# A change to a kernel

A Trainium2 kernel in raw Bass. Each change is traced through the code before it is run; then its result is given, and at the end why.

## The inputs

From the reference program:

~~~python
kernel_name = 'mk_flamingo_gated_d1_seqx_r2_81eb84'
~~~

The reference program's inputs, by name, type and shape:

~~~text
x: float32 [8, 512, 512]
ctx_1024: float32 [8, 512, 512]
g_xattn: float32 [1]
g_ffn: float32 [1]
L0_xattn_Wq_c: float32 [512, 512]
L0_xattn_bq_c: float32 [512]
L0_xattn_Wk_s: float32 [512, 512]
L0_xattn_bk_s: float32 [512]
L0_xattn_Wv_s: float32 [512, 512]
L0_xattn_bv_s: float32 [512]
L0_xattn_Wq_s: float32 [512, 512]
L0_xattn_bq_s: float32 [512]
L0_xattn_Wk_c: float32 [512, 512]
L0_xattn_bk_c: float32 [512]
L0_xattn_Wv_c: float32 [512, 512]
L0_xattn_bv_c: float32 [512]
L0_xattn_Wg: float32 [512, 1024]
L0_xattn_bg: float32 [512]
L0_ffn_router_w: float32 [512, 8]
L0_ffn_router_b: float32 [8]
L0_ffn_expert_w: float32 [8, 512, 512]
L0_ffn_expert_b: float32 [8, 512]
~~~

## The kernel

This version passes the check below. Parts that the changes do not touch are left out, as marked.

~~~python
from contextlib import ExitStack
import concourse.bass as bass
from concourse import mybir
from concourse.alu_op_type import AluOpType as ALU
F32 = mybir.dt.float32
F32R = mybir.dt.float32r
BF16 = mybir.dt.bfloat16
I32 = mybir.dt.int32
ACT = mybir.ActivationFunctionType
AX = mybir.AxisListType.X
P = 128
B, L, H, E = 8, 512, 512, 8
C = H // P
T = L // P
N = B * L
SCALE = float(H) ** -0.5
EPS = 1e-5
HI, LO = 0, 1
PASSES = ((HI, HI), (HI, LO), (LO, HI))
TILES = (N + E * (P - 1)) // P
SLOTS = E * N + TILES * P
EARLY = 20
ROWS, NORMED, PAIR, BIAS, BANK, OUT = 6, 3, 3, 7, 4, 4
LOADS = 4
SP_LOADS = 4
FIRST_LATE = 14
FILLS = 5
LINE = 16
# ... lines 29 to 35 stand in the diff
    def __init__(self, sync, scalar, vector, gpsimd, tensor):
# ... lines 37 to 39 left out
def gated_attention_and_experts(nc, x, ctx_in, g_xattn, g_ffn, Wq_c, bq_c, Wk_s, bk_s, bv_s,
# ... lines 41 to 45 left out
    x1_dram = nc.dram_tensor("x1_rows", (N + 1, ROWX), F32, kind="Internal").ap()
    x1_early = nc.dram_tensor("x1_rows_early", (N - L, ROWX), F32, kind="Internal").ap()
    list_dram = nc.dram_tensor("token_lists", (SLOTS, LINE), I32, kind="Internal").ap()
    with ExitStack() as top:
        def sb(name, shape, dt=F32):
            return top.enter_context(nc.sbuf_tensor(name, shape, dt))
# ... lines 52 to 54 left out
        k.arena = sb("arena", [P, 9, 2, C, H], F32R)
# ... lines 56 to 58 left out
        k.u_row = sb("u_row", [P, 2, H])
        k.u_const = sb("u_const", [P, 2])
# ... lines 61 to 69 left out
        k.tile_no = sb("tile_no", [P, TILES])
# ... lines 71 to 76 stand in the diff
        with nc.sbuf_tensor("pairs_as_f32", [P, 2, 2 * C * L], F32) as pairs_as_f32:
            k.pairs_as_f32 = pairs_as_f32
        k.mm_bank, k.tr_bank, k.u_bank = (
            [top.enter_context(nc.psum_tensor(f"{name}{i}", [P, 512], F32)) for i in range(n)]
            for name, n in (("mm", 2), ("tr", 2), ("u", C)))
        weights = weights_part(nc, top, k, x1_dram, list_dram,
                               dict(Wq_c=Wq_c, bq_c=bq_c, Wk_s=Wk_s, bk_s=bk_s, bv_s=bv_s, Wq_s=Wq_s,
                                        bq_s=bq_s, Wk_c=Wk_c, bk_c=bk_c, bv_c=bv_c, bg=bg, g_xattn=g_xattn,
# ... lines 85 to 91 stand in the diff
            @block.sync
            def _(sp):
                attention.sync(sp, weights.sync(sp), experts.sync(sp))
            @block.scalar
            def _(act):
# ... lines 97 to 106 left out
def product(pe, bank, lhsT, rhs, start=True, stop=True, before=lambda c: None):
    n = 0
    for c in range(C):
        before(c)
        for a, b in PASSES:
            last = pe.matmul(bank, lhsT(a, c), rhs(b, c), start=start and n == 0,
                             stop=stop and n == C * len(PASSES) - 1)
            n += 1
    return last
# ... lines 116 to 128 stand in the diff
    digits = [int(x) for x in name[len(kind):]]
# ... lines 130 to 137 stand in the diff
    def on_desk(n, rows=P):
        place[0] += n
        return desk[0:rows, HI].rearrange("p c h -> p (c h)")[:, place[0] - n:place[0]]
    folded = [[desk[:, LO, 2 * d + i] for i in range(2)] for d in range(2)]
    b_rows, b_cols, ones = on_desk(P, 7 * C), on_desk(4 * C), on_desk(P)
    b_product, b_const = on_desk(2 * C), on_desk(2)
    g_raw, zeros = on_desk(2), on_desk(ROWX // LINE, LINE)
# ... lines 145 to 163 stand in the diff
    VECTORS = ("bk_s", "bq_c", "bk_c", "bq_s", "bv_s", "bv_c", "bg")
# ... lines 165 to 170 stand in the diff
                sp.dma_start(raw[0][i][:, c], w[name][c * P:(c + 1) * P, :]).then_inc(raw_loaded[c], 16)
        def load_second():
            for i, name in enumerate(("Wq_s", "Wk_c")):
                sp.dma_start(raw[1][i], w[name].rearrange("(c p) h -> p c h", p=P)).then_inc(raw_loaded_2, 16)
        def load_small():
# ... lines 176 to 182 left out
            sp.dma_start(x1_dram[N:N + 1, :].rearrange("o (p n) -> (o p) n", p=LINE), zeros).then_inc(small_loaded, 16)
        return load_first, load_second, load_small
    def scalar(act):
        def load_vectors(first, end):
# ... lines 187 to 193 stand in the diff
                act.wait_ge(b_tr, 1)
                act.activation(b_cols, b_bank[:, 0:4 * C], ACT.Copy)
                act.activation(k.bv_col[:].rearrange("p d c -> p (d c)"), b_bank[:, 4 * C:6 * C], ACT.Copy)
                act.activation(k.bg_half[:], b_bank[:, 6 * C:7 * C], ACT.Copy, scale=0.5).then_inc(b_ready, 1)
            elif kind == "W":
                if d == 0:
                    act.wait_ge(raw_loaded[i], 32)
                elif i == 0:
                    act.wait_ge(raw_loaded_2, 32)
                for n in range(2):
# ... lines 204 to 225 stand in the diff
                    act.wait_ge(fold_read, 3)
                    act.wait_ge(router_split, 2 * PARTS - 1)
                act.wait_ge(group_mm, evicted[0])
                act.activation(arena[:, A_X + d, HI, i], bank[i][:], ACT.Copy).then_inc(group_hi, 1)
# ... lines 230 to 233 left out
        def lists_filled():
            act.wait_ge(drams_filled, 16 * FILLS)
        return run, fill_lists, lists_filled
    def gpsimd(pool):
        done = [0]
        def then(ins):
            done[0] += 1
            ins.then_inc(pool_chain, 1)
            pool.wait_ge(pool_chain, done[0])
# ... lines 243 to 255 left out
        then(pool.iota(list_i, pattern=[[N, E]], base=0, channel_multiplier=0))
        pool.tensor_copy(k.rank_of_e[:], rank_i)
        pool.tensor_copy(k.tile_no[:], tile_i)
# ... lines 259 to 280 stand in the diff
        return run, lists_filled
    def vector(dve):
        links = [0]
        def then(ins):
            links[0] += 1
            ins.then_inc(dve_links, 1)
            dve.wait_ge(dve_links, links[0])
# ... lines 288 to 297 left out
        def run(step):
            kind, _, d, i = step
            if kind == "BC":
                dve.wait_ge(b_ready, 1)
                by_direction = b_cols.rearrange("p (d i c) -> p d i c", d=2, i=2)
# ... lines 303 to 318 stand in the diff
                    dve.tensor_tensor(pair[d][n][:, LO, i], raw[d][n][:, i], f32(pair[d][n][:, HI, i]),
                                      ALU.subtract).then_inc(nat_lo, 1)
            elif kind == "SM":
                dve.wait_ge(scalars_ready, 1)
                split_router()
            elif kind == "FOLD":
                dve.wait_ge(fold_mm, i + 1)
# ... lines 326 to 333 stand in the diff
                dve.wait_ge(group_hi, C * d + i + 1)
                dve.tensor_tensor(arena[:, A_X + d, LO, i], bank[i][:], f32(arena[:, A_X + d, HI, i]),
                                  ALU.subtract).then_inc(group_lo, 1)
        return run
    def tensor(pe):
# ... lines 339 to 349 left out
        def run(step):
# ... lines 351 to 357 left out
            elif kind == "AD":
                first_matrix(i, range(C // 2, C))
            elif kind == "A":
# ... lines 361 to 383 stand in the diff
            elif kind == "WARM":
                pe.wait_ge(consts, 1)
                for n in range(WARM):
# ... lines 387 to 393 stand in the diff
def steps_of_a_batch(first, last):
    def one(kind, rel, d, i):
        return [(kind, rel, d, i)]
    cur = lambda kind, d, i: one(kind, 0, d, i)
    prev = (lambda kind, i: one(kind, -1, 0, i)) if not first else (lambda kind, i: [])
    nxt = (lambda kind, i: one(kind, 1, 0, i)) if not last else (lambda kind, i: [])
# ... lines 400 to 410 stand in the diff
        s += cur("Q", 0, 3) + prev("BS", 1) + prev("M", 2) + prev("M", 3) + prev("NM", 0) + prev("NM", 1)
        s += cur("S", 0, 0) + cur("S", 0, 1) + prev("MX", 2)
        s += cur("S", 0, 2) + prev("MX", 3) + cur("S", 0, 3) + cur("NP", 0, 3)
    opened = (lambda names: [step_of(name) for name in names.split()]) if first else (lambda names: [])
# ... lines 415 to 435 stand in the diff
    fetch = (lambda *ks: [("EL", 0, 0, n) for n in ks]) if last else (lambda *ks: [])
    s += cur("V", 1, 3) + fetch(4, 5) + nxt("XN", 2) + nxt("XT", 1) + cur("PT", 1, 3) + cur("U", 1, 2)
    s += nxt("CT", 2) + nxt("XS", 3) + prev("ID", 0) + nxt("XD", 2) + nxt("XT", 2) + nxt("XN", 3)
# ... lines 439 to 464 left out
EXPERT_ORDER = (A_X, WV_S, A_C, CT, XT, WV_C, PAIRS, WG_C)
def attention_part(nc, scope, top, k, x_rows, c_rows, ctx_columns, x1_dram, x1_early, list_dram, expert_w,
                   late_weights, weights):
    arena, ident, ones_bf, before_bf = k.arena, k.ident, k.ones_bf, k.before_bf
    u_row, u_const, c_col, bv_col = k.u_row, k.u_const, k.c_col, k.bv_col
# ... lines 470 to 476 stand in the diff
        return top.enter_context(nc.semaphore(name))
    q_pair = sb("q_pair", [P, 2, C, L], F32R)
# ... lines 479 to 485 stand in the diff
    row_next = sb("row_next", [P, 2, T])
    bn_1 = sb("bn_1", [P, 6])
    stats_flat = sb("stats", [P, 4 * T + LINE - 4])
# ... lines 489 to 498 left out
    l_best = sb("l_best", [P, T])
# ... lines 500 to 506 stand in the diff
        return (normed, diff)[i % 2][:, 0:H // 2].bitcast(BF16).rearrange("p (c t) -> p c t", c=C)
    mm_bank, tr_bank, u_bank = k.mm_bank, k.tr_bank, k.u_bank
# ... lines 509 to 514 left out
    wt_loaded, wt_hi, wt_lo = [sem(f"wt_loaded{i}") for i in range(C)], sem("wt_hi"), sem("wt_lo")
    ex_loaded, ex_hi, ex_lo = [sem(f"ex_loaded{i}") for i in range(E + 1)], sem("ex_hi"), sem("ex_lo")
    q_hi, v_hi, u_hi, pt_hi, ct_hi, xt_hi = (sem(n) for n in ("q_hi", "v_hi", "u_hi", "pt_hi", "ct_hi", "xt_hi"))
    q_lo, v_lo, u_lo, pt_lo, ct_lo, xt_lo = (sem(n) for n in ("q_lo", "v_lo", "u_lo", "pt_lo", "ct_lo", "xt_lo"))
    neg_top_ready, exp_done, probs_ready = sem("neg_top_ready"), sem("exp_done"), sem("probs_ready")
    tanh_done, kept_ready, nd_ready, nd_used, mix_done = (
        sem(n) for n in ("tanh_done", "kept_ready", "nd_ready", "nd_used", "mix_done"))
    nt_first, nt_rest, nt_second, nt_third = (sem(n) for n in ("nt_first", "nt_rest", "nt_second", "nt_third"))
    x1_done, x1_stats, normed_ready = sem("x1_done"), sem("x1_stats"), sem("normed_ready")
    x_scaled, x1_scaled = sem("x_scaled"), sem("x1_scaled")
    x_stats, x_normed, x_dotted, c_dotted = sem("x_stats"), sem("x_normed"), sem("x_dotted"), sem("c_dotted")
    shifted, l_exp_done, one_hot_ready, ranks_read, slots_ready, gate_ready = (
        sem(n) for n in ("shifted", "l_exp_done", "one_hot_ready", "ranks_read", "slots_ready", "gate_ready"))
# ... lines 528 to 538 left out
    def per_dir(b, d, i):
        return 8 * b + 4 * d + i + 1
    def per_batch(b, i):
        return 4 * b + i + 1
    def per_slot(b, t):
        return 2 * b + t // 2 + 1
    def tile(i):
        return slice(i * P, (i + 1) * P)
# ... lines 547 to 553 left out
    def x_of(b, t):
        if isinstance(b, int) and b == 0:
            return k.pairs_as_f32[:, 1, t * H:(t + 1) * H]
# ... lines 557 to 569 stand in the diff
        else:
            engine.wait_ge(in_loaded[place_of("X", b, t)], loads_of("X", b, t))
    def x_stat_of(b, t):
        if isinstance(b, int) and b == 0:
            return weights.first_stats[:, t]
        return mv_x[:, t % 2]
# ... lines 576 to 587 left out
        place = EXPERT_ORDER[n]
        if place in (A_X, A_C, CT):
            engine.wait_ge(q_mm, per_dir(B - 1, 0 if place == A_X else 1, C - 1))
        elif place in (WV_S, WV_C, XT):
# ... lines 592 to 596 left out
        rows = expert_w[place - 1].rearrange("(c p) d -> p c d", p=P)
# ... lines 598 to 601 left out
        kind, rel, d, i = step
# ... lines 603 to 606 left out
        return tr_bank[0 if kind in ("PT", "RK") else 1]
# ... lines 608 to 627 left out
        kind, rel, d, i = step
# ... lines 629 to 636 left out
        elif kind in ("G", "GS"):
# ... lines 638 to 646 left out
    def sync(sp, weights_run, experts_run):
# ... lines 648 to 670 left out
        def store_x1(b, t, last=False):
# ... lines 672 to 675 left out
        def store_stats(b, last=False):
# ... lines 677 to 690 left out
        def load_columns_of_c(b, first=False):
            if first:
# ... lines 693 to 713 stand in the diff
                after_c(b - 1, 0)
# ... lines 715 to 751 left out
            sp.sem_inc(in_loaded[buf], inc)
# ... lines 753 to 767 stand in the diff
        load_rest_of_x(1)
# ... lines 769 to 803 left out
    def tensor(pe, weights_run, experts_run):
# ... lines 805 to 825 left out
        def run(b, steps):
            here = turn[0]
            for step in steps:
                kind, rel, d, i = step
# ... lines 830 to 833 left out
                    bank = gate_bank[i]
# ... lines 835 to 860 stand in the diff
                    if i == 0 and d == 1:
# ... lines 862 to 908 left out
                elif kind == "LG":
# ... lines 910 to 913 left out
                    for c in range(C):
                        for part in range(PARTS):
                            n = PARTS - part
                            last = pe.matmul(bank[:, 0:n * E], part_of_rows(i, part)[:, c],
                                             router_parts[:, c, 0:n].rearrange("p n e -> p (n e)"),
# ... lines 919 to 926 stand in the diff
# ... lines 927 to 948 left out
    def scalar(act, weights_run, experts_run):
        banks = Banks()
        run_weights, fill_lists, lists_filled = weights_run
        def run(b, steps, first=False):
            for kind, rel, d, i in steps:
                bb = b + rel
                bank = banks.take((kind, rel, d, i))
# ... lines 956 to 962 stand in the diff
                    act.wait_ge(v_mm, per_dir(b, d, i))
                    act.activation(v_pair[:, i % 2, HI], bank[:], ACT.Copy).then_inc(v_hi, 1)
# ... lines 965 to 973 left out
                elif kind == "U" and i == T - 1:
                    to = c2s_pair if d == 0 else q_pair
                    for m in range(C):
                        act.wait_ge(u_mm, per_dir(b, d, m))
                        act.activation(to[:, HI, m], u_bank[m][:], ACT.Identity,
                                       bias=bv_col[:, d, m:m + 1]).then_inc(u_hi, 1)
                elif kind == "KC":
# ... lines 981 to 987 stand in the diff
                        if not first:
# ... lines 989 to 992 left out
                elif kind in ("G", "GS"):
                    act.wait_ge(g_mm, per_batch(b, i))
                    act.activation(probs[:, i], bank[:], ACT.Tanh, bias=bg_half[:, i:i + 1],
                                   scale=0.5).then_inc(tanh_done, 1)
                elif kind == "XT":
                    act.wait_ge(xt_tr, per_batch(bb, i))
                    act.activation(arena[:, XT, HI, :, tile(i)], bank[:].rearrange("p (c t) -> p c t", c=C),
                                   ACT.Copy).then_inc(xt_hi, 1)
                elif kind == "CT":
# ... lines 1002 to 1022 stand in the diff
                                   scale=stat[:, 2:3]).then_inc(x_normed, 1)
                elif kind == "NM":
                    act.wait_ge(x1_scaled, per_batch(bb, i))
                    if i > 1:
                        act.wait_ge(lg_mm, per_batch(bb, i) - 2)
                    act.activation((normed, diff)[i % 2][:], x1_of(bb, i), ACT.Identity, bias=stats[:, i, 1:2],
                                   scale=stats[:, i, 2:3]).then_inc(normed_ready, 1)
# ... lines 1030 to 1059 left out
    def vector(dve, weights_run, experts_run):
        banks = Banks()
        chain = {"base": 0, "n": 0}
        def then(ins):
            chain["n"] += 1
            ins.then_inc(dve_chain, 1)
            dve.wait_ge(dve_chain, chain["base"] + chain["n"])
# ... lines 1067 to 1074 left out
        def low(to, bank, hi, bias=None):
# ... lines 1076 to 1078 left out
        def run(b, steps, here_first=False):
            for kind, rel, d, i in steps:
# ... lines 1081 to 1088 stand in the diff
                    dve.wait_ge(v_hi, per_dir(b, d, i))
                    low(v_pair[:, i % 2, LO], bank[:], v_pair[:, i % 2, HI]).then_inc(v_lo, 1)
# ... lines 1091 to 1133 left out
                elif kind == "WT":
                    dve.wait_ge(wt_hi, i + 1)
                    low(arena[:, LATE[i // C], LO, i % C], late_raw(i),
                        arena[:, LATE[i // C], HI, i % C]).then_inc(wt_lo, 1)
                elif kind == "XS":
                    x_is_loaded(dve, bb, i)
# ... lines 1140 to 1147 stand in the diff
                                             scalar=u_const[:, 0:1], op0=ALU.mult, op1=ALU.add,
                                             accum_out=row_next[:, 0, i:i + 1]).then_inc(x_dotted, 1)
                    dve.wait_ge(x_dotted, per_batch(bb, i))
# ... lines 1151 to 1187 left out
                elif kind == "EX":
                    e, c = expert_chunk(i)
# ... lines 1190 to 1197 stand in the diff
                    experts_run(kind, i)
                elif kind == "RT":
# ... lines 1200 to 1241 left out
    def gpsimd(pool, weights_run, experts_run):
        chain = {"base": 0, "n": 0}
        def then(ins):
            chain["n"] += 1
            ins.then_inc(pool_chain, 1)
            await_count(pool, waits_passed, pool_chain, chain["base"] + chain["n"])
        def deviation(stat):
            mean, var, rstd = stat[:, 0:1], stat[:, 1:2], stat[:, 2:3]
            then(pool.tensor_scalar(rstd, var, EPS, None, ALU.add))
            then(pool.tensor_tensor(rstd, rstd, minus_half[:], ALU.pow))
            return pool.tensor_scalar(var, mean, rstd, -1.0, ALU.mult, ALU.mult)
        def scatter_list(t):
            pool.indirect_dma_start(
                out=list_dram, out_offset=bass.IndirectOffsetOnAxis(ap=slot_i[:, t:t + 1], axis=0),
                in_=token_ids[:, t:t + LINE], in_offset=None).then_inc(listed, 16)
        def run(b, steps, after=False):
            for kind, rel, d, i in steps:
# ... lines 1259 to 1265 stand in the diff
                elif kind == "RK":
# ... lines 1267 to 1279 left out
        run_weights, lists_filled = weights_run
# ... lines 1281 to 1296 left out
    part = Part(sync, scalar, vector, gpsimd, tensor)
    part.listed, part.ex_lo = listed, ex_lo
    part.x1_stored, part.stats_stored = x1_stored, stats_stored
    part.x1_copied, part.stats_copied = x1_copied, stats_copied
    part.tiles_read = (xt_tr, x_dotted, c_dotted)
    part.m_tr, part.probs = m_tr, probs
    part.gc_mm, part.g_mm, part.tanh_done, part.nd_used = gc_mm, g_mm, tanh_done, nd_used
    part.q_pair, part.c2s_pair = (pair[:].rearrange("p a c l -> p (a c l)") for pair in (q_pair, c2s_pair))
    part.slot_of_gs = slot_of_gs
    part.mm_bank, part.u_bank = mm_bank, u_bank
# ... lines 1307 to 1311 left out
    weights = k.arena[:, 1:1 + E]
    def sem(name):
        return top.enter_context(nc.semaphore(name))
    place = [0]
# ... lines 1316 to 1328 left out
    q, c2s, slot = k.pairs_as_f32[:, 0], k.pairs_as_f32[:, 1], attention.slot_of_gs
# ... lines 1330 to 1332 left out
    normed = [c2s[:, 2 * H:3 * H], c2s[:, 3 * H:4 * H], q[:, 4 * H:5 * H]]
# ... lines 1334 to 1337 left out
    tr_bank, y_bank = attention.mm_bank, attention.u_bank
# ... lines 1339 to 1344 left out
        sem(n) for n in ("rows_normed", "rows_transposed", "rows_hi", "rows_lo", "expert_mm", "bias_added", "y_ready"))
# ... lines 1346 to 1468 left out
        def then(ins):
            links[0] += 1
            ins.then_inc(chain_s, 1)
            dve.wait_ge(chain_s, links[0])
# ... lines 1473 to 1606 left out
        args.append(nc.dram_tensor(name, a.shape, _mybir.dt.from_np(a.dtype), kind="ExternalInput").ap())
# ... lines 1608 to 1611 left out
~~~

## The check

Each version is built for the chip and then run in the instruction-level simulator with its race detector on. The run must end, and the outputs must be finite and agree with the reference within bounds. A version can fail by a data race, a semaphore race, a deadlock, NaN or inf, wrong values, a read of memory that it has not written, or a refusal by the build. The simulator fills memory that was never written with NaN and refuses most reads of bytes that still belong to an earlier tile.

## Change 1, to the kernel above

~~~diff
--- before.py
+++ after.py
@@ -29,7 +29,7 @@
 ROWX = H + LINE
 PARTS = 3
 WG_S, A_X, A_C, CT, XT, WV_S, WV_C, WG_C, PAIRS = range(9)
-LATE = (WG_C, WV_S, WV_C, WG_S)
+LATE = (WV_S, WV_C, WG_C, WG_S)
 class Shared:
     pass
 class Part:
@@ -71,6 +71,7 @@
         k.minus_half = sb("minus_half", [P, 1])
         k.token_ids = sb("token_ids", [P, T + LINE - 1], I32)
         k.in_tile = sb("in_tile", [P, 3, ROWX])
+        k.x1_tile = sb("x1_tile", [P, 2, H])
         k.junk = sb("junk", [P, H], BF16)
         k.bn_x = sb("bn_x", [P, 6])
         k.mv_x = sb("mv_x", [P, 2, 3])
@@ -85,7 +86,7 @@
                                         g_ffn=g_ffn, router_w=router_w, router_b=router_b))
         with ExitStack() as scope:
             attention = attention_part(nc, scope, top, k, x_rows, c_rows, ctx_columns, x1_dram, x1_early, list_dram,
-                                       expert_w, (Wg_columns[0:H, :], Wv_s_columns, Wv_c_columns,
+                                       expert_w, (Wv_s_columns, Wv_c_columns, Wg_columns[0:H, :],
                                                   Wg_columns[H:2 * H, :]), weights)
         experts = experts_part(nc, top, k, x1_dram, x1_early, list_dram, out_rows, expert_b, attention)
         with nc.Block(no_gpsimd_drain=True) as block:
@@ -116,13 +117,12 @@
 def await_count(engine, carrier, semaphore, count):
     engine.wait_ge(semaphore, count)
     engine.sem_inc(carrier, 1)
-SCALED = 3
 WARM = 20
 FIRST_VECTORS = 3
-WEIGHTS_STEPS = ("WARM", "B", "BC", "W", "ACC", "SC", "AC", "AD", "A", "AE", "FOLD", "SM")
+WEIGHTS_STEPS = ("WARM", "B", "BC", "W", "SC", "AC", "AD", "A", "AE", "FOLD", "SM")
 def opening_steps():
-    names = """WARM0 W00 AC00 W01 AC01 XS0 W02 XS1 XN0 XS2 W03 AC02 XN1 B0 XS3 ACC00 XT0 ACC01 XN2 AC03 XT1 AE00 AE01 AD03
-               XN3 XT2 XT3 AE02 AE03 ACC02 ACC03 W10 BC0"""
+    names = """WARM0 W00 AC00 W01 AC01 XS0 W02 XS1 XN0 XS2 W03 AC02 XN1 B0 XS3 XT0 XN2 AC03 XT1 XN3 AE00 AD03
+               XT2 XT3 FOLD0 AE01 AE02 AE03 W10 BC0"""
     return [step_of(name) for name in names.split()]
 def step_of(name):
     kind = name.rstrip("0123456789")
@@ -130,8 +130,8 @@
     return kind, 0, digits[0] if len(digits) == 2 else 0, digits[-1]
 def weights_part(nc, top, k, x1_dram, list_dram, w):
     arena, ident, desk = k.arena, k.ident, k.slot_as_f32[A_C]
-    bank, b_bank, row_bank = k.u_bank, k.mm_bank[0], k.mm_bank[0]
-    column_bank = (k.u_bank[3], k.mm_bank[1], k.mm_bank[1])
+    bank, b_bank, row_bank = k.u_bank, k.mm_bank[0], k.tr_bank[0]
+    column_bank = (k.mm_bank[0], k.tr_bank[1], k.tr_bank[1])
     def sem(name):
         return top.enter_context(nc.semaphore(name))
     place = [0]
@@ -145,19 +145,18 @@
     in_parts = on_desk(3 * C * E).rearrange("p (n c e) -> p n c e", n=3, c=C)
     router_sb, router_rest = in_parts[:, 0], in_parts[:, 1:3]
     rank_i, tile_i, list_i = (on_desk(n).bitcast(I32) for n in (E, TILES, E))
-    scaled = [on_desk(H) for _ in range(SCALED)]
     first_stats = on_desk(3 * T).rearrange("p (t s) -> p t s", s=3)
-    fill_i = k.slot_as_f32[WG_S][:, HI].rearrange("p c h -> p (c h)")[:, 0:SLOTS // P // FILLS * LINE].bitcast(I32)
+    fill_i = k.x1_tile[:].rearrange("p n h -> p (n h)")[:, 0:SLOTS // P // FILLS * LINE].bitcast(I32)
     raw = [[k.slot_as_f32[WG_C][:, 0], k.slot_as_f32[WG_C][:, 1]],
            [k.slot_as_f32[CT][:, HI], k.slot_as_f32[CT][:, LO]]]
-    pair = [[arena[:, WG_S], arena[:, PAIRS]], [arena[:, WV_S], arena[:, WV_C]]]
+    pair = [[arena[:, WG_S], arena[:, PAIRS]], [arena[:, WG_S], arena[:, WV_C]]]
     raw_loaded, raw_loaded_2 = [sem(f"raw_loaded{c}") for c in range(C)], sem("raw_loaded_of_2")
     b_loaded, small_loaded, filled, drams_filled = sem("b_loaded"), sem("small_loaded"), sem("filled"), sem("drams_filled")
     consts, scalars_ready = sem("consts"), sem("scalars_ready")
     pool_chain, dve_links = sem("w_pool_chain"), sem("w_dve_chain")
     b_tr, b_ready = sem("b_transposed"), sem("b_ready")
     nat_hi, nat_lo = sem("nat_hi"), sem("nat_lo")
-    scaled_up, folded_up, folded_col = sem("scaled_up"), sem("folded_up"), sem("folded_col")
+    folded_up = sem("folded_up")
     router_split = sem("router_split")
     group_mm, group_hi, group_lo = sem("w_group_mm"), sem("w_group_hi"), sem("w_group_lo")
     fold_mm, fold_read = sem("fold_mm"), sem("fold_read")
@@ -165,6 +164,8 @@
     SMALL = 16 * 5
     def column(d, n, c):
         return b_cols[:, C * (2 * d + n) + c:C * (2 * d + n) + c + 1]
+    def folded_so_far(d, n, c):
+        return c + 1 if d == 0 else C + 2 * c + n + 1
     def sync(sp):
         def load_first(c):
             for i, name in enumerate(("Wq_c", "Wk_s")):
@@ -187,7 +188,7 @@
             for i in range(first, end):
                 act.dma_start(b_rows[C * i:C * i + C], w[VECTORS[i]].rearrange("(c p) -> c p", p=P)).then_inc(b_loaded, 16)
         load_vectors(0, FIRST_VECTORS)
-        evicted, added = [0], [0]
+        evicted = [0]
         def run(step):
             kind, _, d, i = step
             if kind == "B":
@@ -204,22 +205,9 @@
                     act.activation(pair[d][n][:, HI, i], raw[d][n][:, i], ACT.Copy).then_inc(nat_hi, 1)
                 if d == 0 and i == 0:
                     load_vectors(FIRST_VECTORS, len(VECTORS))
-            elif kind == "SC":
-                for n in range(d + 1):
-                    if i == 0 and n == 0 and d == 0:
-                        act.wait_ge(b_ready, 1)
-                    to = folded[d][n]
-                    if i > 0:
-                        to = scaled[added[0] % SCALED]
-                        if added[0] >= SCALED:
-                            act.wait_ge(folded_up, added[0] - SCALED + 1)
-                        added[0] += 1
-                    act.activation(to, raw[d][n][:, i], ACT.Copy, scale=column(d, n, i)).then_inc(scaled_up, 1)
             elif kind == "SM":
                 act.wait_ge(small_loaded, SMALL)
                 act.activation(k.tanh_g[:], g_raw, ACT.Tanh).then_inc(scalars_ready, 1)
-            elif kind == "FOLD" and i == 0:
-                act.wait_ge(fold_read, 1)
             elif kind == "AE":
                 evicted[0] += 1
                 if d == 1 and i == 0:
@@ -259,22 +247,9 @@
         pool.tensor_copy(k.list_start[:], list_i)
         pool.tensor_copy(k.list_end[:], list_i).then_inc(consts, 1)
         pool.wait_ge(consts, 2)
-        added = [0]
         def run(step):
             kind, _, d, c = step
-            if kind == "SC" and c > 0:
-                for i in range(d + 1):
-                    n = added[0]
-                    if d == 0:
-                        pool.wait_ge(scaled_up, c + 1)
-                    else:
-                        pool.wait_ge(scaled_up, C + 2 * c + i + 1)
-                    if c > 1:
-                        pool.wait_ge(folded_up, n - d)
-                    pool.tensor_tensor(folded[d][i], folded[d][i], scaled[n % SCALED], ALU.add).then_inc(folded_up, 1)
-                    added[0] += 1
-            elif kind == "FOLD" and c == 2:
-                pool.wait_ge(group_mm, C)
+            if kind == "FOLD" and c == 2:
                 pool.memset(fill_i, N).then_inc(filled, 1)
         def lists_filled():
             pool.wait_ge(drams_filled, 16 * FILLS)
@@ -303,16 +278,15 @@
                 product_of = b_product.rearrange("p (d c) -> p d c", d=2)
                 then(dve.tensor_tensor(product_of, by_direction[:, :, 0], by_direction[:, :, 1], ALU.mult))
                 then(dve.reduce_sum(b_const, product_of, axis=AX))
-            elif kind == "ACC":
-                dve.wait_ge(raw_loaded[i], 32)
-                if i == 0:
-                    dve.wait_ge(b_ready, 1)
-                    ins = dve.tensor_scalar(folded[0][1], raw[0][1][:, i], column(0, 1, i), None, ALU.mult)
-                else:
-                    dve.wait_ge(folded_col, i)
-                    ins = dve.scalar_tensor_tensor(folded[0][1], raw[0][1][:, i], column(0, 1, i), folded[0][1],
-                                                   ALU.mult, ALU.add)
-                ins.then_inc(folded_col, 1)
+            elif kind == "SC":
+                for n in range(d + 1):
+                    if i == 0:
+                        ins = dve.tensor_scalar(folded[d][n], raw[d][n][:, i], column(d, n, i), None, ALU.mult)
+                    else:
+                        dve.wait_ge(folded_up, folded_so_far(d, n, i - 1))
+                        ins = dve.scalar_tensor_tensor(folded[d][n], raw[d][n][:, i], column(d, n, i), folded[d][n],
+                                                       ALU.mult, ALU.add)
+                    ins.then_inc(folded_up, 1)
             elif kind == "W":
                 for n in range(2):
                     dve.wait_ge(nat_hi, 8 * d + 2 * i + n + 1)
@@ -326,8 +300,8 @@
                 if i != 1:
                     ins = dve.tensor_copy(k.c_col[:, i // 2], column_bank[i][:, 0:C])
                 if i != 0:
-                    dve.tensor_scalar(k.u_const[:, i // 2:i // 2 + 1], column_bank[i][:, C:C + 1], SCALE, None, ALU.mult)
-                    ins = dve.tensor_copy(k.u_row[:, i // 2], row_bank[:])
+                    dve.tensor_scalar(k.u_const[:, i - 1:i], column_bank[i][:, C:C + 1], SCALE, None, ALU.mult)
+                    ins = dve.tensor_copy(k.u_row[:, i - 1], row_bank[:])
                 ins.then_inc(fold_read, 1)
                 dve.wait_ge(fold_read, i + 1)
             elif kind == "AE":
@@ -361,23 +335,23 @@
                 if i == 0:
                     pe.wait_ge(nat_lo, 16)
                     pe.wait_ge(group_lo, C)
-                if i == 3:
-                    pe.wait_ge(fold_read, 1)
                 product(pe, bank[i][:], lambda a, c: pair[1][0][:, a, c, i * P:(i + 1) * P],
                         lambda b, c: pair[1][1][:, b, c]).then_inc(group_mm, 1)
             elif kind == "FOLD":
                 if i == 0:
-                    pe.wait_ge(folded_col, C)
-                    pe.wait_ge(group_lo, C)
+                    pe.wait_ge(b_ready, 1)
+                    for m in range(C):
+                        for c in range(C):
+                            last = pe.matmul(column_bank[0][:, m:m + 1], raw[0][1][:, c, m * P:(m + 1) * P],
+                                             column(0, 1, c), start=c == 0, stop=c == C - 1)
                 else:
-                    pe.wait_ge(folded_up, (C - 1, 3 * (C - 1))[i - 1])
+                    at = i - 1
+                    pe.wait_ge(folded_up, folded_so_far(at, at, C - 1))
                     pe.wait_ge(fold_read, i)
-                at = i // 2
-                if i != 1:
-                    for m in range(C):
-                        last = pe.matmul(column_bank[i][:, m:m + 1], folded[at][1][:, m * P:(m + 1) * P], ones[:, 0:1],
-                                         start=True, stop=True)
-                if i != 0:
+                    if at == 1:
+                        for m in range(C):
+                            pe.matmul(column_bank[i][:, m:m + 1], folded[1][1][:, m * P:(m + 1) * P], ones[:, 0:1],
+                                      start=True, stop=True)
                     pe.matmul(column_bank[i][:, C:C + 1], ones, b_const[:, at:at + 1], start=True, stop=True)
                     last = pe.matmul(row_bank[:], ones, folded[at][0], start=True, stop=True)
                 last.then_inc(fold_mm, 1)
@@ -387,7 +361,7 @@
                     pe.transpose(b_bank[:, 0:P], ident[:], ident[:])
         return run
     part = Part(sync, scalar, vector, gpsimd, tensor)
-    part.nat_lo, part.scaled_up, part.fold_read, part.folded_col = nat_lo, scaled_up, fold_read, folded_col
+    part.nat_lo, part.folded_up, part.fold_read, part.drams_filled = nat_lo, folded_up, fold_read, drams_filled
     part.group_mm, part.group_lo, part.router_split = group_mm, group_lo, router_split
     part.first_stats = first_stats
     return part
@@ -400,11 +374,11 @@
     late = (lambda *ns: [("WT", 0, 0, n) for n in ns]) if first else (lambda *ns: [])
     load = (lambda *ks: [("EX", 0, 0, n) for n in ks]) if last else (lambda *ks: [])
     if first:
-        names = """Q00 FOLD0 W11 SM0 Q01 W12 W13 Q02 SC00 SC01 SC02 Q03 SC03 WT0 A10 SC10 FOLD1 SC11 WT1 SC12 SC13 XD0
-                   A11 CT0 CT1 XD1 A12 CT2 CT3 FOLD2 XD2 XD3 A13 WT2 AE10"""
+        names = """Q00 W11 SM0 Q01 W12 Q02 W13 SC00 SC01 Q03 SC02 SC03 A10 SC10 WT0 A11 SC11 SC12 FOLD1 SC13 CT0 A12
+                   CT1 WT1 CT2 A13 CT3 XD0 XD1 FOLD2 XD2 XD3 AE10"""
         s = [step_of(name) for name in names.split()]
-        s += cur("S", 0, 0) + late(3) + [step_of("AE11")] + late(4) + cur("S", 0, 1) + late(5) + late(6)
-        s += cur("S", 0, 2) + late(7) + cur("S", 0, 3) + cur("NP", 0, 3)
+        s += cur("S", 0, 0) + [step_of("AE11")] + cur("S", 0, 1) + late(2)
+        s += cur("S", 0, 2) + late(3) + cur("S", 0, 3) + cur("NP", 0, 3)
     else:
         s = cur("Q", 0, 0) + cur("Q", 0, 1) + cur("Q", 0, 2)
         s += prev("M", 0) + prev("M", 1) + prev("MX", 0) + prev("MX", 1) + prev("BS", 0)
@@ -415,21 +389,21 @@
     s += prev("NT", 0) + prev("BS", 2) + cur("V", 0, 0) + opened("AE12") + cur("PT", 0, 0) + opened("AE13")
     s += prev("NR", 0) + cur("V", 0, 1) + prev("BS", 3) + opened("CD0")
     s += load(0)
-    s += prev("LG", 0) + late(8) + cur("U", 0, 0) + prev("LR", 0) + prev("NM", 2) + cur("PT", 0, 1) + opened("CD1") + prev("NT", 1)
-    s += prev("NR", 1) + cur("V", 0, 2) + cur("PT", 0, 2) + opened("CD2") + late(9) + load(1) + cur("U", 0, 1) + prev("LG", 1)
-    s += prev("LR", 1) + prev("NM", 3) + late(10) + cur("V", 0, 3) + cur("PT", 0, 3) + opened("CD3") + load(2) + prev("NT", 2)
-    s += cur("U", 0, 2) + prev("NR", 2) + late(11) + cur("U", 0, 3) + late(12) + prev("LG", 2) + prev("LR", 2)
+    s += prev("LG", 0) + late(4) + cur("U", 0, 0) + prev("LR", 0) + prev("NM", 2) + cur("PT", 0, 1) + opened("CD1") + prev("NT", 1)
+    s += prev("NR", 1) + cur("V", 0, 2) + cur("PT", 0, 2) + opened("CD2") + late(5) + load(1) + cur("U", 0, 1) + prev("LG", 1)
+    s += prev("LR", 1) + prev("NM", 3) + late(6) + cur("V", 0, 3) + cur("PT", 0, 3) + opened("CD3") + load(2) + prev("NT", 2)
+    s += cur("U", 0, 2) + prev("NR", 2) + late(7) + cur("U", 0, 3) + late(8) + prev("LG", 2) + prev("LR", 2)
     table = (lambda i: one("TB", 0, 0, i)) if last else (lambda i: [])
-    s += cur("Q", 1, 0) + prev("NT", 3) + late(13) + prev("NR", 3) + load(3) + nxt("CD", 0)
-    s += cur("Q", 1, 1) + late(14) + load(4) + nxt("CD", 1) + nxt("XS", 0)
-    s += cur("Q", 1, 2) + prev("LG", 3) + late(15) + prev("LR", 3) + prev("RT", 0) + load(5)
+    s += cur("Q", 1, 0) + prev("NT", 3) + late(9, 10) + prev("NR", 3) + load(3) + nxt("CD", 0)
+    s += cur("Q", 1, 1) + late(11) + load(4) + nxt("CD", 1) + nxt("XS", 0)
+    s += cur("Q", 1, 2) + prev("LG", 3) + late(12) + prev("LR", 3) + prev("RT", 0) + load(5)
     s += cur("Q", 1, 3) + load(6, 7)
     keep = lambda *ns: [("KC", 0, 0, n) for n in ns]
     s += nxt("XN", 0) + cur("S", 1, 0) + prev("RK", 0) + keep(0)
     s += cur("S", 1, 1) + keep(1) + nxt("XD", 0) + cur("S", 1, 2) + keep(2)
-    s += cur("S", 1, 3) + keep(3) + cur("NP", 1, 3) + table(0) + nxt("CD", 2) + cur("V", 1, 0)
+    s += cur("S", 1, 3) + keep(3) + cur("NP", 1, 3) + table(0) + nxt("CD", 2) + cur("V", 1, 0) + late(13, 14)
     s += nxt("XT", 0) + load(8) + cur("PT", 1, 0) + load(9)
-    s += cur("V", 1, 1) + load(10) + nxt("CD", 3) + cur("PT", 1, 1) + table(1) + load(11, 12) + cur("U", 1, 0)
+    s += cur("V", 1, 1) + load(10) + nxt("CD", 3) + late(15) + cur("PT", 1, 1) + table(1) + load(11, 12) + cur("U", 1, 0)
     s += load(13) + nxt("CT", 0) + nxt("XS", 1)
     s += cur("V", 1, 2) + load(14) + nxt("XN", 1) + cur("PT", 1, 2) + table(2) + load(15) + cur("U", 1, 1) + nxt("CT", 1)
     s += nxt("XS", 2) + nxt("XD", 1)
@@ -470,7 +444,7 @@
     bg_half, tanh_g, router_parts = k.bg_half, k.tanh_g, k.router_parts
     rank_of_e, list_end = k.rank_of_e, k.list_end
     minus_half, token_ids, in_tile = k.minus_half, k.token_ids, k.in_tile
-    junk, bn_x, mv_x = k.junk, k.bn_x, k.mv_x
+    junk, bn_x, mv_x, x1_tile = k.junk, k.bn_x, k.mv_x, k.x1_tile
     def sb(name, shape, dt=F32):
         return scope.enter_context(nc.sbuf_tensor(name, shape, dt))
     def sem(name):
@@ -479,7 +453,6 @@
     c2s_pair = sb("c2s_pair", [P, 2, C, L], F32R)
     pt_pair, v_pair = (arena[:, PAIRS, i].rearrange("p (i a) l -> p i a l", i=2) for i in range(2))
     probs = sb("probs", [P, T, L])
-    x1_tile = sb("x1_tile", [P, 2, H])
     diff = sb("diff", [P, H])
     normed = sb("normed", [P, H])
     normed_t = sb("normed_t", [P, 2, C, P], BF16)
@@ -500,7 +473,6 @@
     one_hot = sb("one_hot", [P, T, E], BF16)
     slot_i = sb("slot_i", [P, T], I32)
     kept = (normed[:], diff[:], normed_t[:].rearrange("p n c t -> p (n c t)").bitcast(F32), x1_tile[:, 1])
-    late_rows = (x1_tile[:, 0], x1_tile[:, 1], normed[:], diff[:])
     def part_of_rows(i, part):
         if part < 2:
             return normed_t[:, part]
@@ -557,13 +529,13 @@
         return in_tile[:, place_of("X", b, t), 0:H]
     def c_of(b, t):
         if isinstance(b, int) and b == 0 and t == T - 1:
-            return k.slot_as_f32[WG_S][:, HI, C - 1]
+            return normed[:]
         return in_tile[:, place_of("C", b, t), 0:H]
     def columns_of_c(b, i):
-        slot = WG_S if isinstance(b, int) and b == 0 else CT
+        slot = PAIRS if isinstance(b, int) and b == 0 else CT
         return k.slot_as_f32[slot][:, LO, i]
     def late_raw(i):
-        return late_rows[i % C] if LATE[i // C] == WV_S else k.slot_as_f32[LATE[i // C]][:, LO, i % C]
+        return k.slot_as_f32[LATE[i // C]][:, LO, i % C]
     def x_is_loaded(engine, b, t):
         if isinstance(b, int) and b == 0:
             engine.wait_ge(first_x_loaded[t // 2], 32)
@@ -693,21 +665,15 @@
                 sp.wait_ge(weights.group_mm, C)
             else:
                 await_count(sp, waits_passed_sp, q_mm, per_dir(b - 1, 1, C - 1))
-            to = k.slot_as_f32[WG_S if first else CT][:, LO]
+            to = k.slot_as_f32[PAIRS if first else CT][:, LO]
             sp.dma_start(to, ctx_columns[bass.ds(b, 1)].rearrange("o (c p) l -> p (o c) l", p=P)).then_inc(ct_loaded, 16)
         def load_late(n):
             place, w = LATE[n], late_weights[n]
-            if place == WV_S:
-                for c in range(C):
-                    sp.dma_start(late_rows[c], w[tile(c), :]).then_inc(wt_loaded[n], 16)
-                return
             if place == WG_C:
                 sp.wait_ge(weights.nat_lo, 2 * C)
-                sp.wait_ge(weights.folded_col, C)
-            elif place == WV_C:
+                sp.wait_ge(weights.fold_read, 1)
+            elif place in (WV_C, WG_S):
                 sp.wait_ge(weights.group_mm, 2 * C)
-            else:
-                sp.wait_ge(ct_lo, C)
             sp.dma_start(k.slot_as_f32[place][:, LO], w.rearrange("(c p) o -> p c o", p=P)).then_inc(wt_loaded[n], 16)
         def load_next(b, first=False):
             if first:
@@ -753,15 +719,15 @@
         for t in range(T - 1):
             load_c(0, t)
         load_small()
+        load_columns_of_c(0, first=True)
         load_late(LATE.index(WV_S))
-        load_late(LATE.index(WG_C))
-        load_columns_of_c(0, first=True)
         sp.wait_ge(in_loaded[0], loads_of("C", 0, 0))
         load_c(0, T - 1)
+        load_late(LATE.index(WG_C))
         load_late(LATE.index(WV_C))
         load_late(LATE.index(WG_S))
         load_next(1, first=True)
-        sp.wait_ge(wt_lo, C * (LATE.index(WV_S) + 1))
+        sp.wait_ge(weights.drams_filled, 16 * FILLS)
         load_first_residual(0)
         load_rest_of_c(1)
         load_columns_of_c(1)
@@ -835,26 +801,28 @@
                 if kind == "Q":
                     if i == 0 and d == 0:
                         pe.wait_ge(xt_lo, 4 * b + 4)
+                        if here == 0:
+                            pe.wait_ge(weights.fold_read, 1)
                     product(pe, bank[:], lambda a, c: arena[:, A_X + d, a, c, tile(i)],
                             lambda p, c: arena[:, queries_of(d), p, c], before=lambda c: (
                                 pe.wait_ge(weights_group_lo, C * d + c + 1) if i == 0 and here == 0 else None
                             )).then_inc(q_mm, 1)
                 elif kind == "V":
                     if here == 0 and i == 0:
-                        pe.wait_ge(wt_lo, C * (d + 2))
+                        pe.wait_ge(wt_lo, C * (d + 1))
                     product(pe, bank[:], lambda a, c: arena[:, keys_of(d), a, c, tile(i)],
                             lambda p, c: arena[:, WV_S + d, p, c]).then_inc(v_mm, 1)
                 elif kind == "S":
                     if d == 0 and i == 0:
                         pe.wait_ge(ct_lo, 4 * b + 4)
-                        if here == 0:
-                            pe.wait_ge(weights.fold_read, 3)
                     product(pe, bank[:], lambda a, c: q_pair[:, a, c, tile(i)],
                             lambda p, c: arena[:, keys_of(d), p, c],
                             before=lambda c: pe.wait_ge(q_lo, per_dir(b, d, c)) if i == 0 else None
                             ).then_inc(s_mm, 1)
                 elif kind == "PT":
                     if i == 0:
+                        if here == 0 and d == 0:
+                            pe.wait_ge(weights.fold_read, 3)
                         pe.wait_ge(probs_ready, per_dir(b, d, 3))
                     transposes(bank, lambda n: probs[:, n, tile(i)]).then_inc(pt_tr, 1)
                 elif kind == "U":
@@ -919,8 +887,6 @@
                                              start=c == 0 and part == 0, stop=c == C - 1 and part == PARTS - 1)
                     last.then_inc(lg_mm, 1)
                 elif kind in WEIGHTS_STEPS:
-                    if kind == "FOLD" and i == 1:
-                        pe.wait_ge(q_lo, per_dir(0, 0, 3))
                     weights_run(step)
                 elif kind in EXPERTS_STEPS:
                     experts_run(kind, i)
@@ -956,7 +922,7 @@
                 if kind == "Q":
                     act.wait_ge(q_mm, per_dir(b, d, i))
                     if first and d == 0 and i == 0:
-                        run_weights(("FOLD", 0, 0, 0))
+                        act.wait_ge(weights.fold_read, 1)
                     act.activation(q_pair[:, HI, i], bank[:], ACT.Identity,
                                    bias=c_col[:, d, i:i + 1]).then_inc(q_hi, 1)
                 elif kind == "V":
@@ -981,7 +947,8 @@
                     if i == 0:
                         act.wait_ge(u_lo, 8 * b + 4)
                         if first:
-                            act.wait_ge(wt_lo, C * (LATE.index(WV_S) + 1))
+                            act.wait_ge(c_dotted, T)
+                            lists_filled()
                         else:
                             act.wait_ge(lg_mm, 4 * b)
                     if i == T - 1:
@@ -1002,21 +969,16 @@
                     act.wait_ge(ct_loaded, 16 * (bb + 1))
                     if first and rel == 0 and i == 0:
                         act.wait_ge(weights.nat_lo, 4 * C)
-                        act.wait_ge(weights.scaled_up, 3 * C)
+                        act.wait_ge(weights.folded_up, 3 * C)
                     act.activation(arena[:, CT, HI, i], columns_of_c(bb, i), ACT.Copy).then_inc(ct_hi, 1)
                 elif kind == "WT":
                     if C <= i < C + FILLS:
                         fill_lists(i - C)
-                    elif LATE[i // C] == WG_S and i % C == 0:
-                        lists_filled()
-                        act.wait_ge(c_dotted, T)
-                    if i == 0:
-                        act.wait_ge(weights.scaled_up, C)
-                    if LATE[i // C] == WV_S and i % C == 0:
-                        act.wait_ge(weights.group_mm, 2 * C)
-                    act.wait_ge(wt_loaded[i // C], 16 * (C if LATE[i // C] == WV_S else 1))
+                    if LATE[i // C] == WG_C and i % C == 0:
+                        act.wait_ge(weights.folded_up, C)
+                    act.wait_ge(wt_loaded[i // C], 16)
                     act.activation(arena[:, LATE[i // C], HI, i % C], late_raw(i), ACT.Copy).then_inc(wt_hi, 1)
-                elif kind == "XN":
+                elif kind == "XN" and not (first and rel == 0):
                     act.wait_ge(x_scaled, per_batch(bb, i))
                     rows, stat = x_of(bb, i), x_stat_of(bb, i)
                     act.activation(rows, rows, ACT.Identity, bias=stat[:, 1:2],
@@ -1081,8 +1043,6 @@
                 bb = b + rel
                 bank = banks.take((kind, rel, d, i))
                 if kind == "Q":
-                    if here_first and d == 0 and i == 0:
-                        weights_run(("FOLD", 0, 0, 0))
                     dve.wait_ge(q_hi, per_dir(b, d, i))
                     low(q_pair[:, LO, i], bank[:], q_pair[:, HI, i], c_col[:, d, i:i + 1]).then_inc(q_lo, 1)
                 elif kind == "V":
@@ -1140,8 +1100,19 @@
                     if not (isinstance(bb, int) and bb == 0):
                         dve.wait_ge(x_normed, per_batch(bb, i) - 2)
                     bn_ready(dve.bn_stats(bn_x[:], x_of(bb, i)))
-                    dve.bn_aggr(x_stat_of(bb, i)[:, 0:2], bn_x[:]).then_inc(x_stats, 1)
+                    aggregated = dve.bn_aggr(x_stat_of(bb, i)[:, 0:2], bn_x[:])
+                    if here_first and rel == 0:
+                        then(aggregated)
+                        var, rstd = (x_stat_of(bb, i)[:, n:n + 1] for n in (1, 2))
+                        dve.tensor_scalar(rstd, var, EPS, None, ALU.add).then_inc(x_stats, 1)
+                    else:
+                        aggregated.then_inc(x_stats, 1)
                     dve.wait_ge(x_stats, per_batch(bb, i))
+                elif kind == "XN" and here_first and rel == 0:
+                    dve.wait_ge(x_scaled, per_batch(bb, i))
+                    rows, stat = x_of(bb, i), x_stat_of(bb, i)
+                    dve.tensor_scalar(rows, rows, stat[:, 0:1], stat[:, 2:3], ALU.subtract,
+                                      ALU.mult).then_inc(x_normed, 1)
                 elif kind == "XD":
                     dve.wait_ge(x_normed, per_batch(bb, i))
                     dve.tensor_tensor_reduce(out=junk[:], in0=x_of(bb, i), in1=u_row[:, 0], scale=SCALE,
@@ -1190,8 +1161,6 @@
                     dve.wait_ge(ex_hi, i + 1)
                     raw = k.slot_as_f32[e][:, LO, c]
                     dve.tensor_tensor(arena[:, e, LO, c], raw, f32(arena[:, e, HI, c]), ALU.subtract).then_inc(ex_lo, 1)
-                elif kind == "FOLD" and i == 0:
-                    pass
                 elif kind in WEIGHTS_STEPS:
                     weights_run((kind, rel, d, i))
                 elif kind in EXPERTS_STEPS:
@@ -1259,7 +1228,11 @@
                 bb = b + rel
                 if kind == "XS":
                     await_count(pool, waits_passed, x_stats, per_batch(bb, i))
-                    deviation(x_stat_of(bb, i)).then_inc(x_scaled, 1)
+                    stat = x_stat_of(bb, i)
+                    if isinstance(bb, int) and bb == 0:
+                        pool.tensor_tensor(stat[:, 2:3], stat[:, 2:3], minus_half[:], ALU.pow).then_inc(x_scaled, 1)
+                    else:
+                        deviation(stat).then_inc(x_scaled, 1)
                 elif kind == "BS":
                     await_count(pool, waits_passed, x1_stats, per_batch(bb, i))
                     deviation(stats[:, i]).then_inc(x1_scaled, 1)
~~~

### Trace

1. Hunks in order.
 - `LATE` becomes WV_S, WV_C, WG_C, WG_S, and the tuple of late weights follows it.
 - `x1_tile` moves from the attention scope to the shared object.
 - Opening names: ACC goes, FOLD0 comes in.
 - Banks: `column_bank` is mm0, tr1, tr1; `row_bank` is tr0.
 - `scaled` goes; `fill_i` moves to `x1_tile`; `pair[1][0]` moves to WG_S.
 - SC runs on VectorE under `folded_up`; ScalarE and GpSimd lose it, and `scaled_up` and `folded_col` go.
 - FOLD0 on TensorE multiplies raw weights by `b_cols`; `u_row` and `u_const` are indexed by `i - 1`.
 - Batch step lists: WT, SC, FOLD and late steps move.
 - `c_of` for the last tile moves to `normed`; `columns_of_c` of batch 0 moves to PAIRS; `late_rows` goes.
 - Waits change in `load_late`, the residual load, Q, V, S, PT, KC, CT and WT.
 - XN of batch 0 moves to VectorE; XS splits the deviation.

2. WG_S now holds the first pair and then the second. Can ScalarE's W10 overwrite it while the first product reads it? W has only the raw-load waits. On ScalarE the order is `AE01 AE02 AE03 W10`, and AE03 runs `act.wait_ge(group_mm, evicted[0])` with 4, so all four products of the first group are done. VectorE writes LO only after `nat_hi`, which follows. Closed.

3. FOLD0 reads `raw[0][1][:, c, ...]` and `column(0, 1, c)` after `pe.wait_ge(b_ready, 1)`. Does that cover the raw DMA? ScalarE runs W00, W01, W02 and W03, each after `raw_loaded[i]` reaches 32, and then B0, which raises `b_ready`. All four chunks have landed. Bank mm0 was `b_bank`, whose last reader is the instruction that raises `b_ready`. Each column m runs four matmuls, start at c=0, before the next column starts. The Trainium skill's PSUM page says a first matmul clears the written-bits of the bank and not the data, so finished columns survive.

4. mm0 after FOLD0: VectorE copies columns 0 to 3 to `c_col[:, 0]` and raises `fold_read` to 1. TensorE's Q00 waits `fold_read` 1, and ScalarE waits it before using `c_col` as bias. A13's removed wait guarded u3, which the fold no longer uses.

5. `folded_up` counts. SC00 to SC03 make 1 to 4. SC10 makes 5 and 6, SC11 7 and 8, SC13 11 and 12. SC01 waits 1. SC11 with n=0 waits 4+0+0+1 = 5, with n=1 waits 6. SC13, n=1, waits 4+4+1+1 = 10. FOLD1 waits 4 and FOLD2 waits 4+6+1+1 = 12. SC10 follows SC03 in the list, so no increment is out of place. `b_const` comes from BC0, closed by `then`, before SC00 on VectorE.

6. FOLD1 writes tr1 column 4 and tr0. tr1 was last used by XT; TensorE's Q00 waited `xt_lo` 4, which follows both readers. FOLD2 waits `fold_read` 2, so VectorE has read both banks. The next user of tr0 in the printed lists is PT, which now waits `fold_read` 3; XT of the next batch on tr1 comes later on TensorE. `u_row[:, 0]` and `u_const[:, 0:1]` are written at i=1, before XD0 in VectorE's list, and index 1 at i=2.

7. Is the loop of engines at FOLD1 a deadlock? VectorE blocks for `fold_mm` 2. TensorE reaches FOLD1 after A10 and A11, needing `nat_lo` 16, `group_lo` 4 and `folded_up` 4, all earlier on VectorE. ScalarE's CT0 needs `folded_up` 12 from SC13, which is ahead of CT0 on VectorE. WT0 precedes SC11 on VectorE and needs `wt_hi` 1; ScalarE reaches WT0 after Q03, and its DMA is issued with only `group_mm` 4 ahead in the printed lines. No cycle.

8. Late loads. WV_S LO is written without a wait; no pair now lies there, so nothing precedes it in the printed code. WG_C LO was raw Wk_s: its readers are W0 (`nat_lo` 8) and FOLD0 (`fold_read` 1), both awaited. WG_C HI is Wq_c, read by SC0; ScalarE's WT8 waits `folded_up` 4. WV_C and WG_S wait `group_mm` 8, after the last A. V of direction 0 waits `wt_lo` 4, with WT0 to WT3 before V00; direction 1 waits 8. The gate product's own wait for WG_C and WG_S is in unprinted lines, and V no longer brings the count to 12; that stays open.

9. CT overwrites raw Wq_s and Wk_c. ScalarE waits `nat_lo` 16 and `folded_up` 12, covering W1 and SC1. Batch 0's context columns land in PAIRS LO after `group_mm` 4. `v_pair` reuses that half at V00, which follows S, and S waits `ct_lo` 4, so both readers have finished.

10. `fill_i` takes 37760/128/5 = 59, times 16 = 944 words, within 1024. The memset needs no wait, since `x1_tile` is untouched until then. The residual load waits `drams_filled` 80, and KC waits the same through `lists_filled()` plus `c_dotted` 4 for `normed`. All five fills are issued by WT8, which comes before KC and needs nothing SP issues after that wait. `load_c` for `normed` has no earlier user there.

11. XN on VectorE. XS writes mean and variance, closes with `then`, and writes variance plus EPS to slot 2 with `x_stats`. GpSimd raises it to the power and increments `x_scaled`; XN then computes (x - mean)*rstd, in place on one identical pattern. The result equals the old scale and bias. Does the opening reach `run` with `here_first` set? The call is unprinted. TensorE's `here == 0` conditions on Q00 suit an opening joined to the first batch, though that is indirect. `x_normed` gets 4 from VectorE and 5 onward from ScalarE, whose `x_scaled` chain starts in VectorE after XN3, so the incrementers are ordered.

12. `x1_tile` precedes `pairs_as_f32`, and q_pair is still the first printed allocation in the scope, so that alias holds in the printed lines. Lasting growth is 4 KiB per partition after the scope, where much larger buffers are freed.

13. Every printed hazard closes. The riskiest new access is FOLD0's read of raw WG_C before its reload, closed by `sp.wait_ge(weights.fold_read, 1)`. The unprinted gate wait and the unprinted call are the remaining risk. The forecast is a pass.

Verdict before the run: it passes the check (chance of passing: 77 in 100).

### Result

The version passed the check.

## Why change 1 passed

A near version deadlocked:

~~~text
DeadlockException: Deadlock detected!
simulate(): machine quiescent with 41 timeline(s) still parked — deadlock:
  core 0 I-1617: parked on SemWait { wait: SyncWait { sync_type: semaphore, id: 125, ant_name: Some("v_mm"), wait_mode: sem_ge_imm, wait_value: Some(1), wait_reg: None }, receive_overhead_ns: 8 }
  core 0 I-2613: parked on SemWait { wait: SyncWait { sync_type: semaphore, id: 156, ant_name: Some("v_hi"), wait_mode: sem_ge_imm, wait_value: Some(1), wait_reg: None }, receive_overhead_ns: 7 }
[cut]
~~~

From that version to this one:

~~~diff
--- before.py
+++ after.py
@@ -810,5 +810,5 @@
                 elif kind == "V":
                     if here == 0 and i == 0:
-                        pe.wait_ge(wt_lo, C * (d + 2))
+                        pe.wait_ge(wt_lo, C * (d + 1))
                     product(pe, bank[:], lambda a, c: arena[:, keys_of(d), a, c, tile(i)],
                             lambda p, c: arena[:, WV_S + d, p, c]).then_inc(v_mm, 1)
~~~

The place most easily broken is the wait at each direction's first V, because the change reorders `LATE`. With WV_S first, its low parts are increments 1 to 4 of `wt_lo`. The batch list puts WT0, WT1, `late(2)` and `late(3)` before `cur("V", 0, 0)`, and `late(4)` after it. The new line `pe.wait_ge(wt_lo, C * (d + 1))` asks for 4 in direction 0 and 8 in direction 1. WT4 to WT7 stand before direction 1, so both counts are reached.

The near version kept `C * (d + 2)`, hence 8 at V00. The fifth increment needs WT4, which VectorE runs only after V00, where it waits on `v_hi` 1. ScalarE raises that after `v_mm` 1, and TensorE raises `v_mm` only once past the wait for 8. The message shows the last two links: I-1617 parked on `v_mm` ≥ 1 and I-2613 on `v_hi` ≥ 1. The printed part does not show the `wt_lo` wait, but that line is the whole difference between the versions.

In the kernel before the change, WG_C held increments 1 to 4 and WV_S 5 to 8, with `late(3)` to `late(7)` ahead of V00, so 8 was right there. The rule comes from the code: the increments that a wait needs must not themselves depend, through the other engines' waits, on work behind that wait.

On a chip. No chip run of this version is shown, and a pass in the simulator leaves that open.

The trace in hindsight. The forecast was right. Step 8 decided it: "V of direction 0 waits `wt_lo` 4, with WT0 to WT3 before V00". It did not say that a count of 8 would close a loop, which the near run shows. Step 7's "only `group_mm` 4 ahead" rests partly on SP lines left out. Steps 8 and 11 left open the gate wait and the `here_first` call, both in left-out lines; the pass shows that neither fails in the simulator, not how those lines read.

To carry over. When a list that fixes the order of loads or splits is permuted, recompute every wait that counts into its shared semaphore. Then check that the increments it needs stand before that wait in each engine's step order, or at least do not depend on work behind it.
